# A change to a kernel

A Trainium2 kernel in raw Bass. Each change is traced through the code before it is run; then its result is given, and at the end why.

## The inputs

From the reference program:

~~~python
kernel_name = 'mk_flamingo_gated_d1_seqx_r2_279a30'
~~~

The reference program's inputs, by name, type and shape:

~~~text
x: float32 [8, 512, 512]
ctx_1024: float32 [8, 512, 512]
mask_SxS2_bk1: bool [512, 512]
g_xattn: float32 [1]
g_ffn: float32 [1]
L0_xattn_q_w: float32 [512, 512]
L0_xattn_q_b: float32 [512]
L0_xattn_k_w: float32 [512, 512]
L0_xattn_k_b: float32 [512]
L0_xattn_v_w: float32 [512, 512]
L0_xattn_v_b: float32 [512]
L0_xattn_o_w: float32 [512, 512]
L0_xattn_o_b: float32 [512]
L0_ffn_W_r: float32 [512, 512]
L0_ffn_W_k: float32 [512, 512]
L0_ffn_W_v: float32 [512, 512]
L0_ffn_mu_r: float32 [512]
L0_ffn_mu_k: float32 [512]
~~~

## The kernel

This version passes the check below. Parts that the changes do not touch are left out, as marked.

~~~python
from contextlib import ExitStack
import concourse.bass as bass
from concourse import mybir
F32 = mybir.dt.float32
F32R = mybir.dt.float32r
BF16 = mybir.dt.bfloat16
U8 = mybir.dt.uint8
I32 = mybir.dt.int32
ALU = mybir.AluOpType
ACT = mybir.ActivationFunctionType
P = 128
B, S, D = 8, 512, 512
NH, HD = 16, 32
CH = D // P
TT = S // P
GH = P // HD
GROUPS = NH // GH
TILES = GH * TT
EPS = 1e-5
SCALE = 1.0 / float(HD) ** 0.5
# ... lines 21 to 41 stand in the diff
def build(nc, x, ctx_in, mask, g_xattn, g_ffn, wq, bq, wk, bk, wv, bv, wo, bo, wr, wkk, wvv, mur, muk, ident_d, out, ctx_dram):
    keep = ExitStack()
    stage1 = ExitStack()
    stage2 = ExitStack()
    def sem(name):
        return keep.enter_context(nc.semaphore(name))
    def sb(stack, name, shape, dt=F32):
        return stack.enter_context(nc.sbuf_tensor(name, shape, dt))
    with keep:
        banks = [keep.enter_context(nc.psum_tensor(f"bank{i}", [P, 512], F32)) for i in range(8)]
# ... lines 52 to 54 left out
        bq_col = sb(keep, "bq_col", [P, CH])
        bq_neg = sb(keep, "bq_neg", [P, CH])
        bk_col = sb(keep, "bk_col", [P, CH])
        mur_col = sb(keep, "mur_col", [P, CH])
        muk_col = sb(keep, "muk_col", [P, CH])
        bv_row = sb(keep, "bv_row", [P, D])
        tgbo = sb(keep, "tgbo", [P, D])
        w1_hi = [sb(stage1, f"w{n}_hi", [P, CH, D], F32R) for n in "qkv"]
        w1_lo = [sb(stage1, f"w{n}_lo", [P, CH, D], F32R) for n in "qkv"]
        act_hi = [sb(stage1, f"{n}T_hi", [P, CH, S], F32R) for n in ("x", "c")]
        act_lo = [sb(stage1, f"{n}T_lo", [P, CH, S], F32R) for n in ("x", "c")]
        nat = [sb(stage1, f"{n}_nat", [P, TT, D]) for n in ("x", "c")]
# ... lines 67 to 69 left out
        v_sb = sb(stage1, "v_sb", [P, TT, D])
        pT = sb(stage1, "pT", [P, GH, TT, S])
        neg_s = sb(stage1, "neg_s", [P, SM_RING, S])
        probs = sb(stage1, "probs", [P, P_RING, S])
        mask_big = sb(stage1, "mask_big", [P, TT, S], BF16)
        negmax = sb(stage1, "negmax", [P, TILES])
        den = sb(stage1, "den", [P, 2, TILES])
        rden = sb(stage1, "rden", [P, TILES])
        rden_rep = sb(stage1, "rden_rep", [P, TT, GH, HD])
        ctx_sb = sb(stage1, "ctx_sb", [P, 2, S])
        stats = sb(stage1, "stats", [P, TT, 6])
        mv = sb(stage1, "mv", [P, TT, 2])
        var_eps = sb(stage1, "var_eps", [P, TT])
        newton = sb(stage1, "newton", [P, TT])
        rstd = sb(stage1, "rstd", [P, TT])
        mask_u8 = probs[:].rearrange("p r k -> p (r k)").bitcast(U8)[:, 0:TT * S].rearrange("p (t k) -> p t k", t=TT)
        stage1.close()
        w2_hi = [sb(stage2, f"w2{n}_hi", [P, CH, D], F32R) for n in "okrv"]
        w2_lo = [sb(stage2, f"w2{n}_lo", [P, CH, D], F32R) for n in "okrv"]
        w2_raw = sb(stage2, "w2_raw", [P, 2, CH, D])
        c_raw = sb(stage2, "c_raw", [P, 2, CH, UNIT])
        x_in = sb(stage2, "x_in", [P, 2, UM, D])
        x1 = sb(stage2, "x1", [P, 2, UM, D])
        o_sb = sb(stage2, "o_sb", [P, 2, UM, D])
        c_hi = sb(stage2, "c_hi", [P, CH, UNIT], F32R)
        c_lo = sb(stage2, "c_lo", [P, CH, UNIT], F32R)
        xh = sb(stage2, "xh", [P, UM, D])
        xT = sb(stage2, "xT", [P, 2, CH, 1 + UNIT])
        diff = sb(stage2, "diff", [P, CH, UNIT])
        mix = [sb(stage2, f"mix_{n}", [P, CH, UNIT]) for n in "kr"]
        mix_hi = [sb(stage2, f"mix_{n}_hi", [P, CH, UNIT], F32R) for n in "kr"]
        mix_lo = [sb(stage2, f"mix_{n}_lo", [P, CH, UNIT], F32R) for n in "kr"]
        relu = sb(stage2, "relu", [P, UM, D])
        kact = sb(stage2, "kact", [P, UM, D])
        kact_hi = sb(stage2, "kact_hi", [P, CH, UNIT], F32R)
        kact_lo = sb(stage2, "kact_lo", [P, CH, UNIT], F32R)
        recept = sb(stage2, "recept", [P, UM, D])
# ... lines 107 to 112 left out
        s_bank, pt_bank, pv_bank, side_bank = banks[0:2], banks[2:4], banks[4], banks[5:8]
# ... lines 114 to 117 left out
        mask_ld = sem("mask_ld")
        w_ld = [sem(f"w_ld{n}") for n in range(3)]
        consts = sem("consts")
        mask_done = sem("mask_done")
        w_hi_done, w_lo_done = sem("w_hi_done"), sem("w_lo_done")
        x_ld, c_ld = sem("x_ld"), sem("c_ld")
        bn_done, mv_done, pool_chain, xhat_done = sem("bn_done"), sem("mv_done"), sem("pool_chain"), sem("xhat_done")
        side_mm, side_hi, side_done = sem("side_mm"), sem("side_hi"), sem("side_done")
        stacked = [sem("stacked0"), sem("stacked1")]
        s_mm, s_min, p_exp, p_tr = sem("s_mm"), sem("s_min"), sem("p_exp"), sem("p_tr")
        pt_out = [sem("pt_out_dve"), sem("pt_out_act")]
        rden_calc, rden_ready = sem("rden_calc"), sem("rden_ready")
        ctx_st = [sem("ctx_st0"), sem("ctx_st1")]
# ... lines 131 to 140 left out
        relu_done, kact_done, kacthi_done, kactlo_done, recept_done = (
            sem("relu_done"), sem("kact_done"), sem("kacthi_done"), sem("kactlo_done"), sem("recept_done"))
        y_done, o_done = sem("y_done"), sem("o_done")
        out_st = [sem("out_st0"), sem("out_st1")]
        def side_no(b, item):
            if b is None:
                return PROLOGUE.index(item)
            order = ORDER_LAST if isinstance(b, int) and b == B - 1 else ORDER
            return b * SIDE_PER_BATCH + len(PROLOGUE) + order.index(item)
        def side_bank_of(b, item):
            if b is None:
                return side_bank[PROLOGUE.index(item) % SIDE_BANKS]
            order = ORDER_LAST if isinstance(b, int) and b == B - 1 else ORDER
            return side_bank[(len(PROLOGUE) + order.index(item)) % SIDE_BANKS]
        def hi_no(b, item):
# ... lines 156 to 167 stand in the diff
            return b * 2 + g // 2 + 1
        def is_last(b):
            return isinstance(b, int) and b == B - 1
        def tile_no(b, c, i):
            return b * (GROUPS * TILES) + (c * TILES + i)
        def where(c, i):
            c, i = c + i // TILES, i % TILES
            return c % 2, i // TT, i % TT
        def blocks(bank):
            return bank[:].rearrange("p (a t) -> p a t", a=TT)
        def apart(engine):
            engine.sem_inc(unused, 1)
        block = keep.enter_context(nc.Block())
        @block.sync
        def _(sp):
            def load_nat(b):
                sp.dma_start(nat[0][:], x[bass.ds(b * S, S), :].rearrange("(t p) c -> p t c", p=P)).then_inc(x_ld, 16)
                sp.dma_start(nat[1][:], ctx_in[bass.ds(b * S, S), :].rearrange("(t p) c -> p t c", p=P)).then_inc(c_ld, 16)
# ... lines 186 to 193 left out
            sp.dma_start(gates[:, 0:1], g_xattn.to_broadcast([P, 1])).then_inc(small_ld, 16)
            sp.dma_start(gates[:, 1:2], g_ffn.to_broadcast([P, 1])).then_inc(small_ld, 16)
            sp.dma_start(bv_row[:], bv.to_broadcast([P, D])).then_inc(small_ld, 16)
            sp.dma_start(tgbo[:], bo.to_broadcast([P, D])).then_inc(small_ld, 16)
            sp.dma_start(mask_u8, mask.rearrange("(t p) k -> p t k", p=P)).then_inc(mask_ld, 16)
            load_w(2, wv)
            def stack_group(b, kind, n):
                which = "QK".index(kind)
                dst = stack[n % 2][which]
                sp.wait_ge(side_hi, hi_no(b, (kind, n)) + 1)
                apart(sp)
                for r in ((0, 1), (0, 2))[which]:
                    for j in range(GH):
                        sp.dma_start(dst[HD * r:HD * r + HD, j, :].bitcast(F32),
                                     qk_hi[which][HD * j:HD * j + HD, :].bitcast(F32)).then_inc(
                            stacked[n % 2], 16)
                sp.wait_ge(side_done, done(side_no(b, (kind, n))))
                apart(sp)
                r = (2, 1)[which]
                for j in range(GH):
                    sp.dma_start(dst[HD * r:HD * r + HD, j, :].bitcast(F32),
                                 qk_lo[which][HD * j:HD * j + HD, :].bitcast(F32)).then_inc(
                        stacked[n % 2], 16)
            stack_group(None, "Q", 0)
# ... lines 218 to 235 stand in the diff
                        load_nat(b + 1)
                    if c == 2 and is_last(b):
                        sp.wait_ge(side_mm, side_no(b, ("K", 3)) + 1)
                        apart(sp)
                        for n, w in enumerate((wo, wkk, wr, wvv)):
                            if n >= 2:
                                sp.wait_ge(w2_lo_done, n - 1)
                            sp.dma_start(w2_raw[:, n % 2], w.rearrange("(a p) e -> p a e", p=P)).then_inc(w2_ld[n % 2], 16)
            with sp.Fori(0, B - 1) as b:
# ... lines 245 to 251 stand in the diff
                sp.dma_start(x_in[:, h], x[bass.ds(b * S + h * UNIT, UNIT), :].rearrange(
                    "(m p) c -> p m c", p=P)).then_inc(x2_ld[h], 16)
            load_unit(0, 0)
            load_unit(0, 1)
            def step2(b, h):
                if not is_last(b):
                    sp.wait_ge(c2_lo, b * 2 + h + 1)
                    apart(sp)
# ... lines 260 to 266 stand in the diff
            with sp.Fori(0, B - 1) as b:
                step2(b, 0)
                step2(b, 1)
# ... lines 270 to 289 stand in the diff
                        pe.wait_ge(xhat_done, of * TT + n + 1)
                    else:
                        pe.wait_ge(c_ld, of * 16 + 16)
                    rows = nat[n // TT][:, n % TT, :]
                    for a in range(CH):
# ... lines 295 to 314 stand in the diff
                    pe.wait_ge(stacked[slot], stack_uses(b, c + i // TILES) * STACK_DMAS * 16)
                pe.wait_ge(s_min, tile_no(b, c, i) + 1)
                nc.tensor.matmul(s_bank[i % S_BANKS][:], stack[slot][0][:, j, q * P:(q + 1) * P],
# ... lines 318 to 333 stand in the diff
                        head = c * GH + j
                        nc.tensor.matmul(pv_bank[j * HD:(j + 1) * HD, :], v_sb[:, a, head * HD:(head + 1) * HD],
                                         pT[:, j, a, :], start=(a == 0), stop=(a == TT - 1))
            pe.wait_ge(ident_ld, 16)
# ... lines 338 to 345 stand in the diff
                for c in range(GROUPS):
# ... lines 347 to 357 stand in the diff
            def o_proj(b, h):
                u = b * 2 + h
                pe.wait_ge(c2_lo, u + 1)
                pe.wait_ge(x1_done, u * UM)
                for m in range(UM):
                    three_terms(o_bank[m][:], c_hi, c_lo, w2_hi[0], w2_lo[0],
# ... lines 364 to 370 stand in the diff
                        mm = nc.tensor.transpose(k_bank[m][:, a * P:(a + 1) * P], xh[:, m, a * P:(a + 1) * P], ident[:])
                    mm.then_inc(t_mm, 1)
            def k_proj(b, h):
                pe.wait_ge(mixlo_done[0], b * 2 + h + 1)
                for m in range(UM):
                    for half in range(2):
                        n = 2 * m + half
                        mm = three_terms(k_bank[m][:, half * UNIT:(half + 1) * UNIT], w2_hi[1], w2_lo[1],
                                         mix_hi[0], mix_lo[0], lambda w, a: w[:, a, n * P:(n + 1) * P],
                                         lambda r, a: r[:, a, :])
                    mm.then_inc(k_mm, 1)
# ... lines 382 to 395 stand in the diff
            pe.wait_ge(w2_lo_done, 4)
            o_proj(0, 0)
            o_proj(0, 1)
            transposes(0, 0)
            def step2(b, h):
# ... lines 401 to 404 left out
                elif not is_last(b):
                    transposes(b + 1, 0)
                v_proj(b, h)
                if not is_last(b):
                    o_proj(b + 1, h)
            with pe.Fori(0, B - 1) as b:
                step2(b, 0)
                step2(b, 1)
            step2(B - 1, 0)
# ... lines 414 to 427 stand in the diff
                    return
                if kind in "QK":
                    if n == 4:
                        act.wait_ge(stacked[1], stack_uses(b, 3) * STACK_DMAS * 16)
# ... lines 432 to 438 stand in the diff
                    nc.scalar.copy(act_hi[n // TT][:, :, t * P:(t + 1) * P], blocks(bank)).then_inc(side_hi, 1)
                if kind in "QK":
                    which = "QK".index(kind)
# ... lines 442 to 451 stand in the diff
                k = i % TILES
                nc.scalar.activation(probs[:, i % P_RING, :], neg_s[:, i % SM_RING, :], ACT.Exp,
                                     bias=negmax[:, k:k + 1], scale=-1.0,
                                     accum_out=den[:, g, k:k + 1]).then_inc(p_exp, 1)
            def probs_out(b, c, i):
                _, j, q = where(c, i)
                act.wait_ge(p_tr, tile_no(b, c, i) + 1 + P_RING)
                nc.scalar.copy(pT[:, j, :, q * P:(q + 1) * P], blocks(pt_bank[i % 2])).then_inc(pt_out[1], 1)
            split_w(0)
# ... lines 461 to 483 stand in the diff
            def context_hi(b, h):
                act.wait_ge(c2_ld[h], b * 16 + 16)
                act.wait_ge(o_mm, (b * 2 + h) * UM)
                nc.scalar.copy(c_hi[:], c_raw[:, h]).then_inc(c2_hi, 1)
            def xT_out(b, h):
                u = b * 2 + h
                if h == 1:
                    act.wait_ge(xT_done, u * UM)
                    nc.scalar.copy(xT[:, 1, :, 0:1], xT[:, 0, :, UNIT:UNIT + 1]).then_inc(carry_done, 1)
                for m in range(UM):
                    act.wait_ge(t_mm, u * UM + m + 1)
                    nc.scalar.copy(xT[:, h, :, 1 + m * P:1 + (m + 1) * P], blocks(k_bank[m])).then_inc(xT_done, 1)
            def mixed_hi(b, h, n):
                act.wait_ge(mix_done[n], (b * 2 + h + 1) * CH)
                nc.scalar.copy(mix_hi[n][:], mix[n][:]).then_inc(mixhi_done[n], 1)
# ... lines 499 to 513 stand in the diff
                if not (h and is_last(b)):
                    nb, nh = (b, 1) if h == 0 else (b + 1, 0)
                    xT_out(nb, nh)
                    mixed_hi(nb, nh, 0)
                    mixed_hi(nb, nh, 1)
# ... lines 519 to 523 left out
            with act.Fori(0, B - 1) as b:
                step2(b, 0)
                step2(b, 1)
            step2(B - 1, 0)
# ... lines 528 to 535 stand in the diff
                                               in1=w1_hi[n][:], op0=ALU.mult, op1=ALU.subtract).then_inc(w_lo_done, 1)
            def layer_stats(b):
                dve.wait_ge(x_ld, b * 16 + 16)
                dve.wait_ge(mv_done, b * TT)
                dve.wait_ge(xhat_done, b * TT)
                for t in range(TT):
                    nc.vector.bn_stats(stats[:, t, :], nat[0][:, t, :]).then_inc(bn_done, 1)
                for t in range(TT):
# ... lines 544 to 555 stand in the diff
                    w, t = n // TT, slice(n % TT * P, (n % TT + 1) * P)
                    nc.vector.tensor_tensor(act_lo[w][:, :, t], blocks(bank), act_hi[w][:, :, t],
                                            ALU.subtract).then_inc(side_done, 1)
                if kind in "QK":
                    which = "QK".index(kind)
                    bias = (bq_neg, bk_col)[which][:, n % 4:n % 4 + 1]
# ... lines 562 to 573 stand in the diff
                                               3e38, ALU.add, ALU.min, negmax[:, k:k + 1]).then_inc(s_min, 1)
            def probs_out(b, c, i):
                _, j, q = where(c, i)
                dve.wait_ge(p_tr, tile_no(b, c, i) + 1 + P_RING)
                nc.vector.tensor_copy(pT[:, j, :, q * P:(q + 1) * P], blocks(pt_bank[i % 2])).then_inc(pt_out[0], 1)
# ... lines 579 to 585 stand in the diff
                nc.vector.tensor_copy(rden_rep[:], src).then_inc(rden_ready, 1)
            layer_stats(0)
            dve.wait_ge(consts, 2)
            nc.vector.tensor_scalar(tgbo[:], tgbo[:], tg[:, 0:1], None, ALU.mult).then_inc(consts, 1)
            split_w(0)
# ... lines 591 to 600 stand in the diff
            def batch(b):
                for c in range(GROUPS):
# ... lines 603 to 610 stand in the diff
                            layer_stats(b + 1)
                        if is_last(b) and c == GROUPS - 1 and i in (2, 5, 8, 11):
                            n = (i - 2) // 3
                            dve.wait_ge(w2_hi_done, n + 1)
# ... lines 615 to 621 stand in the diff
            def context_lo(b, h):
                dve.wait_ge(c2_hi, b * 2 + h + 1)
                nc.vector.tensor_tensor(c_lo[:], c_raw[:, h], c_hi[:], ALU.subtract).then_inc(c2_lo, 1)
            def residual1(b, h):
# ... lines 626 to 632 stand in the diff
                                                   in1=x_in[:, h, m], op0=ALU.mult, op1=ALU.add).then_inc(x1_done, 1)
                dve.wait_ge(mv2_done, u * UM)
                dve.wait_ge(xh_done, u * UM)
                for m in range(UM):
# ... lines 637 to 642 left out
            def mixes(b, h):
# ... lines 644 to 647 left out
                dve.wait_ge(mix_done[1], u * CH)
                nc.vector.tensor_tensor(diff[:], xT[:, h, :, 1:1 + UNIT], xT[:, h, :, 0:UNIT],
                                        ALU.subtract).then_inc(diff_done, 1)
                dve.wait_ge(diff_done, u + 1)
                for n, mu in ((0, muk_col), (1, mur_col)):
                    dve.wait_ge(mixlo_done[n], u)
                    for a in range(CH):
                        nc.vector.scalar_tensor_tensor(out=mix[n][:, a], in0=diff[:, a], scalar=mu[:, a:a + 1],
                                                       in1=xT[:, h, a, 0:UNIT], op0=ALU.mult,
                                                       op1=ALU.add).then_inc(mix_done[n], 1)
# ... lines 658 to 661 left out
            def step2(b, h):
                u = b * 2 + h
                more = not (h and is_last(b))
                nb, nh = (b, 1) if h == 0 else (b + 1, 0)
# ... lines 666 to 672 stand in the diff
                                                   op0=ALU.max, op1=ALU.mult).then_inc(kact_done, 1)
                dve.wait_ge(kacthi_done, u + 1)
                nc.vector.tensor_tensor(kact_lo[:].rearrange("p a t -> p (a t)"), kact[:].rearrange("p m d -> p (m d)"),
                                        kact_hi[:].rearrange("p a t -> p (a t)"), ALU.subtract).then_inc(kactlo_done, 1)
                if not is_last(b):
# ... lines 678 to 687 stand in the diff
            nc.vector.memset(xT[:, 0, :, 0:1], 0.0).then_inc(mask_done, 1)
            dve.wait_ge(mask_done, 2)
            context_lo(0, 0)
            dve.wait_ge(consts, 3)
# ... lines 692 to 695 left out
            with dve.Fori(0, B - 1) as b:
                step2(b, 0)
                step2(b, 1)
            step2(B - 1, 0)
# ... lines 700 to 706 stand in the diff
                def link(ins):
                    n[0] += 1
                    ins.then_inc(sem_, 1)
                    pool.wait_ge(sem_, base + n[0])
                    apart(pool)
                link(nc.gpsimd.tensor_scalar(ve, var, EPS, None, ALU.add))
                link(nc.gpsimd.tensor_scalar(t.bitcast(I32), ve.bitcast(I32), -0.5, RSQRT_MAGIC, ALU.mult, ALU.add))
                link(nc.gpsimd.tensor_copy(y, t))
                for _ in range(NEWTON):
                    link(nc.gpsimd.tensor_tensor(t, y, y, ALU.mult))
                    link(nc.gpsimd.tensor_tensor(t, t, ve, ALU.mult))
                    link(nc.gpsimd.tensor_scalar(t, t, -0.5, 1.5, ALU.mult, ALU.add))
                    link(nc.gpsimd.tensor_tensor(y, y, t, ALU.mult))
            def normalise(b):
                pool.wait_ge(mv_done, (b + 1) * TT)
                apart(pool)
                inverse_root(b * CHAIN, pool_chain, mv[:, :, 1], var_eps[:], rstd[:], newton[:])
                for t in range(TT):
                    nc.gpsimd.tensor_scalar(nat[0][:, t, :], nat[0][:, t, :], mv[:, t, 0:1], rstd[:, t:t + 1],
                                            ALU.subtract, ALU.mult).then_inc(xhat_done, 1)
            normalise(0)
            with pool.Fori(0, B - 1) as b:
                normalise(b + 1)
            def add_bias(b, h):
                pool.wait_ge(x2_ld[h], b * 16 + 16)
                nc.gpsimd.tensor_tensor(x_in[:, h], x_in[:, h], tgbo[:, None, :].to_broadcast([P, UM, D]),
                                        ALU.add).then_inc(xb_done, 1)
            def normalise2(b, h):
# ... lines 735 to 740 left out
                for m in range(UM):
                    nc.gpsimd.tensor_scalar(xh[:, m], x1[:, h, m], mv2[:, m, 0:1], rstd2[:, m:m + 1],
                                            ALU.subtract, ALU.mult).then_inc(xh_done, 1)
            def step2(b, h):
                u = b * 2 + h
                if not (h and is_last(b)):
# ... lines 747 to 753 stand in the diff
            add_bias(0, 1)
            normalise2(0, 0)
            with pool.Fori(0, B - 1) as b:
                step2(b, 0)
                step2(b, 1)
            step2(B - 1, 0)
            step2(B - 1, 1)
def kernel(x, ctx_1024, mask_SxS2_bk1, g_xattn, g_ffn, L0_xattn_q_w, L0_xattn_q_b, L0_xattn_k_w, L0_xattn_k_b,
# ... lines 762 to 766 left out
    def turned(w):
        return np.ascontiguousarray(np.asarray(w).T)
    def columns(v):
        return np.ascontiguousarray(np.asarray(v).reshape(CH, P).T)
    def row(v):
        return np.asarray(v).reshape(1, -1)
    arrays = {
        "x": np.asarray(x).reshape(B * S, D),
        "ctx": np.asarray(ctx_1024).reshape(B * S, D),
# ... lines 776 to 786 left out
    args = [nc.dram_tensor(name, a.shape, mybir.dt.from_np(a.dtype), kind="ExternalInput").ap()
            for name, a in arrays.items()]
    out = nc.dram_tensor("out", (B * S, D), F32, kind="ExternalOutput").ap()
    ctx_dram = nc.dram_tensor("ctx_dram", (B * D, S), F32, kind="Internal").ap()
    build(nc, *args, out, ctx_dram)
    result = run_bass_kernel_spmd(nc, [arrays], core_ids=[0])
    return result.results[0]["out"].reshape(B, S, D)
~~~

## The check

Each version is built for the chip and then run in the instruction-level simulator with its race detector on. The run must end, and the outputs must be finite and agree with the reference within bounds. A version can fail by a data race, a semaphore race, a deadlock, NaN or inf, wrong values, a read of memory that it has not written, or a refusal by the build. The simulator fills memory that was never written with NaN and refuses most reads of bytes that still belong to an earlier tile.

## Change 1, to the kernel above

~~~diff
--- before.py
+++ after.py
@@ -21,21 +21,35 @@
 MASKED = 2.0 ** 100
 RSQRT_MAGIC = float(0x5F3759DF)
 NEWTON = 3
-SIDE_AT = [
-    {0: [("Q", 1)], 1: [("K", 1)], 4: [("V", 0)], 7: [("V", 1)], 10: [("V", 2)], 13: [("V", 3)], 16: [("R", 0)]},
-    {0: [("Q", 2)], 1: [("K", 2)], 16: [("R", 1)]},
-    {0: [("Q", 3)], 1: [("K", 3)]} | {4 + n: [("T", n)] for n in range(8)} | {16: [("R", 2)]},
-    {0: [("Q", 4)], 1: [("K", 4)], 16: [("R", 3)]},
+PARTS = 3
+END = TILES + 1
+def parts(kind, n, first, steps=(0, 1, 2)):
+    return {first + at: [(kind, n, part)] for part, at in enumerate(steps)}
+PE_SIDE = [
+    parts("Q", 1, 0) | parts("K", 1, 3) | parts("V", 2, 9, (0, 3, 7)),
+    parts("Q", 2, 0) | parts("K", 2, 3) | parts("V", 3, 9, (0, 3, 7)),
+    parts("Q", 3, 0) | parts("K", 3, 3) | {s: [("T", n, 0)] for n, s in enumerate((6, 8, 9, 10, 12, 13, 14, 16))},
+    parts("Q", 4, 0) | parts("K", 4, 3) | parts("V", 0, 6) | parts("V", 1, 10, (0, 2, 6)),
 ]
-PROLOGUE = [("T", n) for n in range(8)] + [("Q", 0), ("K", 0)]
-NEXT_BATCH = [("T", n) for n in range(8)] + [("Q", 4), ("K", 4)]
-ORDER = [item for c in range(GROUPS) for step in range(TILES + 1) for item in SIDE_AT[c].get(step, [])]
+OUT_SIDE = [
+    {3: [("Q", 1)], 6: [("K", 1)], END: [("V", 2)]},
+    {2: [("R", 0)], 3: [("Q", 2)], 6: [("K", 2)], END: [("V", 3)]},
+    {2: [("R", 1)], 3: [("Q", 3)], 6: [("K", 3)]}
+    | {s + 1: [("T", n)] for n, s in enumerate((6, 8, 9, 10, 12, 13, 14, 16))},
+    {2: [("R", 2)], 3: [("Q", 4)], 6: [("K", 4)], 9: [("V", 0)], END: [("V", 1), ("R", 3)]},
+]
+PROLOGUE = [("T", n) for n in range(8)] + [("Q", 0), ("K", 0), ("V", 0), ("V", 1)]
+NEXT_BATCH = [("T", n) for n in range(8)] + [("Q", 4), ("K", 4), ("V", 0), ("V", 1)]
+ORDER = [item for c in range(GROUPS) for item in
+         [i[:2] for step in range(END) for i in PE_SIDE[c].get(step, []) if i[2] == 0] + [("R", c)]]
 ORDER_LAST = [item for item in ORDER if item not in NEXT_BATCH]
 SIDE_BANKS = 3
 SIDE_PER_BATCH = len(ORDER)
-HI_PER_BATCH = len([i for i in ORDER if i[0] != "V"])
+HI_PER_BATCH, HI_PROLOGUE = (len([i for i in items if i[0] != "V"]) for items in (ORDER, PROLOGUE))
 assert SIDE_PER_BATCH % SIDE_BANKS == 0
 SM_RING, P_RING, S_BANKS = 4, 4, 2
+HEAD = 1
+DMA_HEAD = 16
 STACK_DMAS = 6 * GH
 UNIT = 256
 UM = UNIT // P
@@ -156,12 +170,11 @@
             if b is None:
                 return PROLOGUE.index(item)
             order = [i for i in (ORDER_LAST if isinstance(b, int) and b == B - 1 else ORDER) if i[0] != "V"]
-            return b * HI_PER_BATCH + len(PROLOGUE) + order.index(item)
+            return b * HI_PER_BATCH + HI_PROLOGUE + order.index(item)
         def done(number):
             return number + 1 + SIDE_BANKS
-        def items(b, c, step):
-            last = isinstance(b, int) and b == B - 1
-            return [i for i in SIDE_AT[c].get(step, []) if not (last and i in NEXT_BATCH)]
+        def listed(table, b, c, step):
+            return [i for i in table[c].get(step, []) if not (is_last(b) and i[:2] in NEXT_BATCH)]
         def previous_r(b, c):
             return done(side_no(b, ("R", c - 1))) if c else b * SIDE_PER_BATCH + len(PROLOGUE) + SIDE_BANKS
         def stack_uses(b, g):
@@ -218,18 +231,18 @@
             stack_group(None, "K", 0)
             def batch(b):
                 for c in range(GROUPS):
-                    for step in range(TILES + 1):
-                        for kind, n in items(b, c, step):
+                    for step in range(END + 1):
+                        for kind, n in listed(OUT_SIDE, b, c, step):
                             if kind == "Q":
-                                sp.wait_ge(s_mm, tile_no(b, c, 0))
+                                sp.wait_ge(s_mm, tile_no(b, c, 0) + HEAD)
                                 apart(sp)
                             if kind in "QK":
                                 stack_group(b, kind, n)
                             if kind == "R":
                                 sp.wait_ge(side_done, done(side_no(b, (kind, n))))
                                 apart(sp)
-                                sp.dma_start(ctx_dram[bass.ds(b * D + c * P, P), :], ctx_sb[:, c % 2, :]).then_inc(
-                                    ctx_st[c % 2], 16)
+                                sp.dma_start(ctx_dram[bass.ds(b * D + n * P, P), :], ctx_sb[:, n % 2, :]).then_inc(
+                                    ctx_st[n % 2], 16)
                     if c == 0 and not is_last(b):
                         sp.wait_ge(side_mm, b * SIDE_PER_BATCH + len(PROLOGUE))
                         apart(sp)
@@ -245,7 +258,7 @@
                 batch(b)
             batch(B - 1)
             for s in range(2):
-                sp.wait_ge(ctx_st[s], 16 * 2 * B)
+                sp.wait_ge(ctx_st[s], 16 * 2 * B + DMA_HEAD)
             def load_unit(b, h):
                 sp.dma_start(c_raw[:, h], ctx_dram[bass.ds(b * D, D), :].rearrange("(a p) t -> p a t", p=P)[
                     :, :, h * UNIT:(h + 1) * UNIT]).then_inc(c2_ld[h], 16)
@@ -260,7 +273,7 @@
                     sp.wait_ge(x1_done, (b * 2 + h + 1) * UM)
                     apart(sp)
                     load_unit(b + 1, h)
-                sp.wait_ge(o_done, b * 2 + h + 1)
+                sp.wait_ge(o_done, b * 2 + h + 1 + HEAD)
                 apart(sp)
                 sp.dma_start(out[bass.ds(b * S + h * UNIT, UNIT), :].rearrange("(m p) c -> p m c", p=P),
                              o_sb[:, h]).then_inc(out_st[h], 16)
@@ -270,20 +283,24 @@
             step2(B - 1, 0)
             step2(B - 1, 1)
             for s in range(2):
-                sp.wait_ge(out_st[s], 16 * B)
+                sp.wait_ge(out_st[s], 16 * B + DMA_HEAD)
         @block.tensor
         def _(pe):
-            def three_terms(dst, w_hi, w_lo, r_hi, r_lo, lhs, rhs):
-                terms = [(w_hi, r_lo), (w_lo, r_hi), (w_hi, r_hi)]
-                for n, (left, right) in enumerate(terms):
-                    for a in range(CH):
-                        mm = nc.tensor.matmul(dst, lhs(left, a), rhs(right, a), start=(n == 0 and a == 0),
-                                              stop=(n == 2 and a == CH - 1))
+            def one_term(part, dst, w_hi, w_lo, r_hi, r_lo, lhs, rhs):
+                left, right = ((w_hi, r_lo), (w_lo, r_hi), (w_hi, r_hi))[part]
+                for a in range(CH):
+                    mm = nc.tensor.matmul(dst, lhs(left, a), rhs(right, a), start=(part == 0 and a == 0),
+                                          stop=(part == PARTS - 1 and a == CH - 1))
                 return mm
-            def side(b, c, kind, n):
+            def three_terms(*operands):
+                for part in range(PARTS):
+                    mm = one_term(part, *operands)
+                return mm
+            def side(b, kind, n, part):
                 item = (kind, n)
                 bank = side_bank_of(b, item)
-                pe.wait_ge(side_done, side_no(b, item) + 1)
+                if part == 0:
+                    pe.wait_ge(side_done, side_no(b, item) + 1)
                 if kind == "T":
                     of = 0 if b is None else b + 1
                     if n < TT:
@@ -295,20 +312,27 @@
                         mm = nc.tensor.transpose(bank[:, a * P:(a + 1) * P], rows[:, a * P:(a + 1) * P], ident[:])
                 if kind in "QK":
                     which = "QK".index(kind)
-                    if n in (0, 4):
+                    if n in (0, 4) and part == 0:
                         pe.wait_ge(side_done, done(side_no(b, ("T", TT * which + TT - 1))))
                     cols = slice((n % 4) * P, (n % 4 + 1) * P)
-                    mm = three_terms(bank[:], w1_hi[which], w1_lo[which], act_hi[which], act_lo[which],
-                                     lambda w, a: w[:, a, cols], lambda r, a: r[:, a, :])
+                    mm = one_term(part, bank[:], w1_hi[which], w1_lo[which], act_hi[which], act_lo[which],
+                                  lambda w, a: w[:, a, cols], lambda r, a: r[:, a, :])
                 if kind == "V":
-                    mm = three_terms(bank[:], act_hi[1], act_lo[1], w1_hi[2], w1_lo[2],
-                                     lambda w, a: w[:, a, n * P:(n + 1) * P], lambda r, a: r[:, a, :])
+                    share = 2 * PARTS * CH // PARTS
+                    for at in range(part * share, (part + 1) * share):
+                        k, term, a = at // (PARTS * CH), at // CH % PARTS, at % CH
+                        keys = 2 * (n % 2) + k
+                        left, right = ((act_hi[1], w1_lo[2]), (act_lo[1], w1_hi[2]), (act_hi[1], w1_hi[2]))[term]
+                        mm = nc.tensor.matmul(bank[:, k * UNIT:(k + 1) * UNIT], left[:, a, keys * P:(keys + 1) * P],
+                                              right[:, a, n // 2 * UNIT:(n // 2 + 1) * UNIT],
+                                              start=(term == 0 and a == 0), stop=(term == PARTS - 1 and a == CH - 1))
                 if kind == "R":
-                    pe.wait_ge(rden_ready, b * GROUPS + c + 1)
+                    pe.wait_ge(rden_ready, b * GROUPS + n + 1 + HEAD)
                     for q in range(TT):
                         mm = nc.tensor.transpose(bank[:, q * P:(q + 1) * P],
                                                  rden_rep[:, q].rearrange("p j d -> p (j d)"), ident[:])
-                mm.then_inc(side_mm, 1)
+                if kind in "TR" or part == PARTS - 1:
+                    mm.then_inc(side_mm, 1)
             def scores(b, c, i):
                 slot, j, q = where(c, i)
                 if i % TILES == 0:
@@ -318,16 +342,14 @@
                                  stack[slot][1][:, j, :], start=True, stop=True).then_inc(s_mm, 1)
             def transpose_probs(b, c, i):
                 pe.wait_ge(p_exp, tile_no(b, c, i) + 1 + SM_RING)
-                pe.wait_ge(pt_out[i % 2], b * (GROUPS * TILES // 2) + (c * TILES + i) // 2)
+                pe.wait_ge(pt_out[i % 2], b * (GROUPS * TILES // 2) + (c * TILES + i) // 2 + HEAD)
                 for a in range(TT):
                     mm = nc.tensor.transpose(pt_bank[i % 2][:, a * P:(a + 1) * P],
                                              probs[:, i % P_RING, a * P:(a + 1) * P], ident[:])
                 mm.then_inc(p_tr, 1)
             def context(b, c):
                 for s in range(2):
-                    pe.wait_ge(pt_out[s], (b * GROUPS + c + 1) * (TILES // 2))
-                if c == 0:
-                    pe.wait_ge(side_done, done(side_no(b, ("V", TT - 1))))
+                    pe.wait_ge(pt_out[s], (b * GROUPS + c + 1) * (TILES // 2) + HEAD)
                 pe.wait_ge(side_done, previous_r(b, c))
                 for a in range(TT):
                     for j in range(GH):
@@ -338,8 +360,10 @@
             for kind, n in PROLOGUE:
                 if kind in "QK":
                     pe.wait_ge(w_lo_done, 1 + "QK".index(kind))
-                side(None, 0, kind, n)
-            pe.wait_ge(w_lo_done, 3)
+                if kind == "V":
+                    pe.wait_ge(w_lo_done, 3)
+                for part in range(1 if kind == "T" else PARTS):
+                    side(None, kind, n, part)
             for i in range(2):
                 scores(0, 0, i)
             def batch(b):
@@ -347,11 +371,13 @@
                     for i in range(TILES):
                         if not (is_last(b) and c == GROUPS - 1 and i + 2 >= TILES):
                             scores(b, c, i + 2)
-                        for kind, n in items(b, c, i):
-                            side(b, c, kind, n)
+                        for kind, n, part in listed(PE_SIDE, b, c, i):
+                            side(b, kind, n, part)
                         transpose_probs(b, c, i)
+                    for kind, n, part in listed(PE_SIDE, b, c, TILES):
+                        side(b, kind, n, part)
                     context(b, c)
-                    side(b, c, "R", c)
+                    side(b, "R", c, 0)
             with pe.Fori(0, B - 1) as b:
                 batch(b)
             batch(B - 1)
@@ -364,7 +390,7 @@
                                 lambda w, a: w[:, a, m * P:(m + 1) * P], lambda r, a: r[:, a, :]).then_inc(o_mm, 1)
             def transposes(b, h):
                 u = b * 2 + h
-                pe.wait_ge(kact_done, u * UM)
+                pe.wait_ge(kact_done, u * UM + HEAD)
                 for m in range(UM):
                     pe.wait_ge(xh_done, u * UM + m + 1)
                     for a in range(CH):
@@ -382,14 +408,14 @@
             def r_proj(b, h):
                 u = b * 2 + h
                 pe.wait_ge(mixlo_done[1], u + 1)
-                pe.wait_ge(recept_done, u * UM)
+                pe.wait_ge(recept_done, u * UM + HEAD)
                 for m in range(UM):
                     three_terms(r_bank[m][:], mix_hi[1], mix_lo[1], w2_hi[2], w2_lo[2],
                                 lambda w, a: w[:, a, m * P:(m + 1) * P], lambda r, a: r[:, a, :]).then_inc(r_mm, 1)
             def v_proj(b, h):
                 u = b * 2 + h
-                pe.wait_ge(kactlo_done, u + 1)
-                pe.wait_ge(y_done, u * UM)
+                pe.wait_ge(kactlo_done, u + 1 + HEAD)
+                pe.wait_ge(y_done, u * UM + HEAD)
                 for m in range(UM):
                     three_terms(v_bank[m][:], kact_hi, kact_lo, w2_hi[3], w2_lo[3],
                                 lambda w, a: w[:, a, m * P:(m + 1) * P], lambda r, a: r[:, a, :]).then_inc(v_mm, 1)
@@ -414,14 +440,13 @@
             step2(B - 1, 1)
         @block.scalar
         def _(act):
-            act.sem_inc(p_exp, SM_RING)
             act.wait_ge(small_ld, 16 * 8)
             nc.scalar.activation(tg[:], gates[:], ACT.Tanh).then_inc(consts, 1)
             nc.scalar.mul(bq_neg[:], bq_col[:], -SCALE).then_inc(consts, 1)
             def split_w(n):
                 act.wait_ge(w_ld[n], 16)
                 nc.scalar.mul(w1_hi[n][:], pT[:, n], -SCALE if n == 0 else 1.0).then_inc(w_hi_done, 1)
-            def side(b, c, kind, n):
+            def side(b, kind, n):
                 item = (kind, n)
                 bank = side_bank_of(b, item)
                 if kind == "V":
@@ -432,7 +457,7 @@
                     elif n:
                         act.wait_ge(stacked[(n - 1) % 2], stack_uses(b, n - 1) * STACK_DMAS * 16)
                 if kind == "R":
-                    act.wait_ge(ctx_st[c % 2], (b * 2 + c // 2) * 16)
+                    act.wait_ge(ctx_st[n % 2], (b * 2 + n // 2) * 16 + DMA_HEAD)
                 act.wait_ge(side_mm, side_no(b, item) + 1)
                 if kind == "T":
                     t = n % TT
@@ -442,10 +467,10 @@
                     bias = (bq_neg, bk_col)[which][:, n % 4:n % 4 + 1]
                     nc.scalar.activation(qk_hi[which][:], bank[:], ACT.Identity, bias=bias).then_inc(side_hi, 1)
                 if kind == "R":
-                    nc.scalar.copy(ctx_sb[:, c % 2, :], bank[:]).then_inc(side_hi, 1)
+                    nc.scalar.copy(ctx_sb[:, n % 2, :], bank[:]).then_inc(side_hi, 1)
             def exp(b, c, i):
                 if i == TILES:
-                    act.wait_ge(rden_ready, b * GROUPS + c)
+                    act.wait_ge(rden_ready, b * GROUPS + c + HEAD)
                 act.wait_ge(s_min, tile_no(b, c, i) + 1 + S_BANKS)
                 act.wait_ge(p_tr, tile_no(b, c, i) + 1)
                 g = (c + i // TILES) % 2
@@ -461,23 +486,25 @@
             for kind, n in PROLOGUE:
                 if (kind, n) == ("T", TT):
                     split_w(1)
-                side(None, 0, kind, n)
-            split_w(2)
+                if (kind, n) == ("Q", 0):
+                    split_w(2)
+                side(None, kind, n)
             exp(0, 0, 0)
             def batch(b):
                 for c in range(GROUPS):
                     for i in range(TILES):
                         if not (is_last(b) and c == GROUPS - 1 and i + 1 >= TILES):
                             exp(b, c, i + 1)
-                        for kind, n in items(b, c, i):
-                            side(b, c, kind, n)
+                        for kind, n in listed(OUT_SIDE, b, c, i):
+                            side(b, kind, n)
                         if i % 2:
                             probs_out(b, c, i)
                         if is_last(b) and c == GROUPS - 1 and i in (2, 5, 8, 11):
                             n = (i - 2) // 3
                             act.wait_ge(w2_ld[n % 2], 16 * (n // 2 + 1))
                             nc.scalar.copy(w2_hi[n][:], w2_raw[:, n % 2]).then_inc(w2_hi_done, 1)
-                    side(b, c, "R", c)
+                    for kind, n in listed(OUT_SIDE, b, c, END):
+                        side(b, kind, n)
             with act.Fori(0, B - 1) as b:
                 batch(b)
             batch(B - 1)
@@ -499,15 +526,15 @@
             def step2(b, h):
                 u = b * 2 + h
                 for m in range(UM):
-                    act.wait_ge(kact_done, u * UM)
+                    act.wait_ge(kact_done, u * UM + HEAD)
                     act.wait_ge(k_mm, u * UM + m + 1)
                     nc.scalar.activation(relu[:, m], k_bank[m][:], ACT.Relu).then_inc(relu_done, 1)
-                act.wait_ge(kact_done, (u + 1) * UM)
+                act.wait_ge(kact_done, (u + 1) * UM + HEAD)
                 nc.scalar.copy(kact_hi[:].rearrange("p a t -> p (a t)"),
                                kact[:].rearrange("p m d -> p (m d)")).then_inc(kacthi_done, 1)
                 if not is_last(b):
                     context_hi(b + 1, h)
-                act.wait_ge(y_done, u * UM)
+                act.wait_ge(y_done, u * UM + HEAD)
                 for m in range(UM):
                     act.wait_ge(r_mm, u * UM + m + 1)
                     nc.scalar.activation(recept[:, m], r_bank[m][:], ACT.Sigmoid).then_inc(recept_done, 1)
@@ -528,8 +555,6 @@
             step2(B - 1, 1)
         @block.vector
         def _(dve):
-            dve.sem_inc(s_min, S_BANKS)
-            dve.sem_inc(side_done, SIDE_BANKS)
             def split_w(n):
                 dve.wait_ge(w_hi_done, n + 1)
                 nc.vector.scalar_tensor_tensor(out=w1_lo[n][:], in0=pT[:, n], scalar=-SCALE if n == 0 else 1.0,
@@ -544,12 +569,15 @@
                     dve.wait_ge(bn_done, b * TT + t + 1)
                     apart(dve)
                     nc.vector.bn_aggr(mv[:, t, :], stats[:, t, :]).then_inc(mv_done, 1)
-            def side(b, c, kind, n):
+            def side(b, kind, n):
                 item = (kind, n)
                 bank = side_bank_of(b, item)
                 if kind == "V":
                     dve.wait_ge(side_mm, side_no(b, item) + 1)
-                    nc.vector.tensor_tensor(v_sb[:, n, :], bank[:], bv_row[:], ALU.add).then_inc(side_done, 1)
+                    cols = slice(n // 2 * UNIT, (n // 2 + 1) * UNIT)
+                    nc.vector.tensor_tensor(v_sb[:, 2 * (n % 2):2 * (n % 2) + 2, cols],
+                                            bank[:].rearrange("p (k e) -> p k e", k=2),
+                                            bv_row[:, None, cols].to_broadcast([P, 2, UNIT]), ALU.add).then_inc(side_done, 1)
                     return
                 dve.wait_ge(side_hi, hi_no(b, item) + 1)
                 if kind == "T":
@@ -562,12 +590,12 @@
                     nc.vector.scalar_tensor_tensor(out=qk_lo[which][:], in0=bank[:], scalar=bias, in1=qk_hi[which][:],
                                                    op0=ALU.add, op1=ALU.subtract).then_inc(side_done, 1)
                 if kind == "R":
-                    nc.vector.tensor_tensor(ctx_sb[:, c % 2, :], pv_bank[:], ctx_sb[:, c % 2, :],
+                    nc.vector.tensor_tensor(ctx_sb[:, n % 2, :], pv_bank[:], ctx_sb[:, n % 2, :],
                                             ALU.mult).then_inc(side_done, 1)
             def mask_and_min(b, c, i):
                 _, _, q = where(c, i)
                 k = i % TILES
-                dve.wait_ge(s_mm, tile_no(b, c, i) + 1)
+                dve.wait_ge(s_mm, tile_no(b, c, i) + 1 + HEAD)
                 dve.wait_ge(p_exp, tile_no(b, c, i) + 1)
                 apart(dve)
                 nc.vector.tensor_tensor_reduce(neg_s[:, i % SM_RING, :], s_bank[i % S_BANKS][:], mask_big[:, q, :], 1.0,
@@ -579,7 +607,7 @@
             def reciprocals(b, c):
                 g = b * GROUPS + c
                 dve.wait_ge(p_exp, (g + 1) * TILES + SM_RING)
-                dve.wait_ge(rden_ready, g)
+                dve.wait_ge(rden_ready, g + HEAD)
                 nc.vector.reciprocal(rden[:], den[:, c % 2, :]).then_inc(rden_calc, 1)
                 dve.wait_ge(rden_calc, g + 1)
                 src = rden[:].rearrange("p (j q) -> p q j", j=GH)[:, :, :, None].to_broadcast([P, TT, GH, HD])
@@ -591,10 +619,11 @@
             for kind, n in PROLOGUE:
                 if (kind, n) == ("T", TT):
                     split_w(1)
-                side(None, 0, kind, n)
-            dve.wait_ge(mask_ld, 16)
-            nc.vector.tensor_scalar(mask_big[:], mask_u8, MASKED, None, ALU.mult).then_inc(mask_done, 1)
-            split_w(2)
+                if (kind, n) == ("V", 0):
+                    dve.wait_ge(mask_ld, 16)
+                    nc.vector.tensor_scalar(mask_big[:], mask_u8, MASKED, None, ALU.mult).then_inc(mask_done, 1)
+                    split_w(2)
+                side(None, kind, n)
             dve.wait_ge(mask_done, 1)
             for i in range(2):
                 mask_and_min(0, 0, i)
@@ -603,8 +632,8 @@
                     for i in range(TILES):
                         if not (is_last(b) and c == GROUPS - 1 and i + 2 >= TILES):
                             mask_and_min(b, c, i + 2)
-                        for kind, n in items(b, c, i):
-                            side(b, c, kind, n)
+                        for kind, n in listed(OUT_SIDE, b, c, i):
+                            side(b, kind, n)
                         if i % 2 == 0:
                             probs_out(b, c, i)
                         if c == 1 and i == 8 and not is_last(b):
@@ -615,7 +644,8 @@
                             nc.vector.tensor_tensor(w2_lo[n][:], w2_raw[:, n % 2], w2_hi[n][:],
                                                     ALU.subtract).then_inc(w2_lo_done, 1)
                     reciprocals(b, c)
-                    side(b, c, "R", c)
+                    for kind, n in listed(OUT_SIDE, b, c, END):
+                        side(b, kind, n)
             with dve.Fori(0, B - 1) as b:
                 batch(b)
             batch(B - 1)
@@ -626,7 +656,7 @@
                 u = b * 2 + h
                 dve.wait_ge(xb_done, u + 1)
                 if not (isinstance(b, int) and b == 0):
-                    dve.wait_ge(o_done, u - 1)
+                    dve.wait_ge(o_done, u - 1 + HEAD)
                 for m in range(UM):
                     dve.wait_ge(o_mm, u * UM + m + 1)
                     nc.vector.scalar_tensor_tensor(out=x1[:, h, m], in0=o_bank[m][:], scalar=tg[:, 0:1],
@@ -666,7 +696,7 @@
                 if more:
                     residual1(nb, nh)
                 mixed_lo(b, h, 1)
-                dve.wait_ge(kactlo_done, u)
+                dve.wait_ge(kactlo_done, u + HEAD)
                 for m in range(UM):
                     dve.wait_ge(relu_done, u * UM + m + 1)
                     nc.vector.scalar_tensor_tensor(out=kact[:, m], in0=k_bank[m][:], scalar=0.0, in1=relu[:, m],
@@ -678,10 +708,10 @@
                     context_lo(b + 1, h)
                 if more:
                     mixes(nb, nh)
-                dve.wait_ge(out_st[h], b * 16)
+                dve.wait_ge(out_st[h], b * 16 + DMA_HEAD)
                 for m in range(UM):
                     dve.wait_ge(v_mm, u * UM + m + 1)
-                    dve.wait_ge(recept_done, u * UM + m + 1)
+                    dve.wait_ge(recept_done, u * UM + m + 1 + HEAD)
                     nc.vector.scalar_tensor_tensor(out=o_sb[:, h, m], in0=v_bank[m][:], scalar=tg[:, 1:2],
                                                    in1=recept[:, m], op0=ALU.mult, op1=ALU.mult).then_inc(y_done, 1)
             dve.wait_ge(c2_ld[0], 16)
@@ -700,7 +730,12 @@
             step2(B - 1, 1)
         @block.gpsimd
         def _(pool):
-            pool.sem_inc(p_tr, P_RING)
+            for ring, length in ((side_done, SIDE_BANKS), (s_min, S_BANKS), (p_exp, SM_RING), (p_tr, P_RING)):
+                pool.sem_inc(ring, length)
+            for signal in (s_mm, *pt_out, rden_ready, kact_done, y_done, recept_done, kactlo_done, o_done):
+                pool.sem_inc(signal, HEAD)
+            for signal in (*ctx_st, *out_st):
+                pool.sem_inc(signal, DMA_HEAD)
             CHAIN = 3 + 4 * NEWTON
             def inverse_root(base, sem_, var, ve, y, t):
                 n = [0]
@@ -747,7 +782,7 @@
                     normalise2(*((b, 1) if h == 0 else (b + 1, 0)))
                 if not is_last(b):
                     add_bias(b + 1, h)
-                pool.wait_ge(y_done, (u + 1) * UM)
+                pool.wait_ge(y_done, (u + 1) * UM + HEAD)
                 nc.gpsimd.tensor_tensor(o_sb[:, h], o_sb[:, h], x1[:, h], ALU.add).then_inc(o_done, 1)
             pool.wait_ge(consts, 3)
             add_bias(0, 0)
~~~

### Trace

1. Hunks in order.
 - Tables: `SIDE_AT` becomes `PE_SIDE` (three parts per item) and `OUT_SIDE`. `PROLOGUE` gains V0 and V1. `HEAD`, `DMA_HEAD` and `END` are new.
 - Numbering: `hi_no` uses `HI_PROLOGUE`; `items` becomes `listed`.
 - SP: the new step range, R stores indexed by n, waits on `s_mm`, `ctx_st`, `o_done`, `out_st` raised.
 - PE: `one_term`, V split by key pair and column half in one side bank, raised waits, V wait dropped from `context`, side work at step 16.
 - ACT: head increment removed, `split_w(2)` earlier, R later.
 - DVE: head increments removed, new V output shape, mask and `split_w(2)` before V0, R later.
 - Pool: all head increments on 4 rings, 10 compute signals and 4 DMA semaphores.

2. Numbering. `ORDER`: c0 Q1,K1,V2,R0 (0-3); c1 Q2,K2,V3,R1 (4-7); c2 Q3,K3,T0-T7,R2 (8-18); c3 Q4,K4,V0,V1,R3 (19-23). That is 24, divisible by 3; the prologue has 12, so banks repeat each batch. Dictionary keys do not collide (V2 and V3 at 9,12,16; V0 at 6,7,8 and V1 at 10,12,16; T at 6,8,9,10,12,13,14,16 beside 0-5). `HI_PROLOGUE`=10, `HI_PER_BATCH`=20. The last batch keeps 12 items, in order.

3. Does `OUT_SIDE` retire items in that order? c0: Q1@3, K1@6, V2@17. c1: R0@2, Q2@3, K2@6, V3@17. c2: R1@2, Q3, K3, T at 7,9,10,11,13,14,15,17. c3: R2@2, Q4@3, K4@6, V0@9, then V1 and R3 at 17. It equals `ORDER`. ACT and DVE run 0-15 then `END`=17; no entry is at 16. SP runs `range(END + 1)`, so 17 is included.

4. Could the bank waits deadlock? PE item k waits for item k-3. T3 at PE step 10 needs T0, retired at 7; T7 at 16 needs T4, retired at 13. K4 at c3 step 3 needs T7, retired at c2 `END` after PE step 16. V0 at c3 step 6 needs R2, retired at step 2; R3 needs K4, retired at 6. Next batch's V2 at step 9 needs R3 from the previous `END`. Scores of group c+1, issued at i=14, need K(c+1), whose parts end at step 5 and which retires at 6. No item waits forward.

5. V arithmetic and PSUM bits. `share`=2*3*4//3=8. at 0-11 is k=0, 12-23 is k=1; each has terms 0,1,2 with a=0..3. Start fires at at=0 and 12. Does the second start destroy k=0? The Trainium skill's PSUM page says a first matmul clears the bank's written bits, not data, and k=0 has no later accumulation. Nothing else enters that bank between V parts: steps 9,12,16 or 10,12,16 contain no other side item. `side_mm` rises only at part 2.

6. V shapes. V0/V1 give columns 0-255 for keys 0-1 and 2-3; V2/V3 give 256-511. The DVE output is [P,2,256], the bank view [P,2,256], `bv_row[:, None, cols].to_broadcast([P, 2, UNIT])` the same. One PSUM input, SBUF output: legal.

7. Does `context` read `v_sb` too early once its V wait is gone? c=0 waits for 24b+15, so every item through the preceding V1 and R3 is done. c=1 waits for R0. c=2, first reader of columns 256 and up, waits `done(R1)`, after V2 and V3. Overwrites: next V0/V1 retire in c3 after `side_mm` on matmuls issued behind `context(b,1)`; the TensorE page keeps matmul completion in program order. V2 of the next batch is likewise behind `context(b,3)`.

8. R is late. `pv_bank`: `context(b,c)` still waits `previous_r`. `rden_rep`: `reciprocals(b,c)` at `END` follows DVE's R(c-1) at step 2, which followed `side_hi` after PE read it. `ctx_sb`: R2 waits `ctx_st[0]` at (2b+1)*16+16, which needs R0's store, issued by SP in c1. In the last batch SP stays in the `w2_raw` loop until DVE c3 i=5; R2 and R3 on ACT need only the R0 and R1 stores, already issued. No cycle.

9. Heads. Could `s_mm` ≥ 2 be met by two PE increments without the pool's? Pool executes all `sem_inc` before `normalise(0)`, whose `.then_inc(xhat_done, 1)` gates PE's first transpose. PE's first `side_done` ≥ 1 is also pool-only. Therefore every PE increment, and every ACT/DVE ring or signal increment (all behind `side_mm` or later), follows all heads. `rden_ready` ≥ 1 before the first reciprocal, `ctx_st` ≥ 16 before R0 and `o_done` ≥ 1 have the pool as the only possible source or follow it.

10. Shifts. `s_mm`: SP and DVE raised. `pt_out`: both PE waits. `rden_ready`: PE, ACT, DVE. `kact_done`: PE, ACT twice. `y_done`: PE, ACT, pool. `recept_done`: PE, DVE. `kactlo_done`: PE, DVE. `o_done`: SP, DVE. `ctx_st`, `out_st`: inner and final. Waits in left-out lines cannot be examined. The DMA page asks that a DMA semaphore be 0 at first DMA use, while `ctx_st` and `out_st` start at 16 here. The count still cannot let a wait pass early: each slot's next store follows the prior store's wait on ACT or DVE, so one DMA per semaphore is in flight. Whether a tool objects to the nonzero start is not shown; it remains as a risk.

11. Prologue. ACT runs `split_w(2)` before Q0, with `w_ld[2]` issued before SP's stacks. DVE runs it before V0, after retiring K0, and PE waits `w_lo_done` 3 before V0. `pT[:, 2]` is first overwritten by `probs_out`, after p_tr, after V0. The mask bytes in `probs` are read by DVE before the `s_min` increments that release `exp(0,0,0)`. That closes both aliases.

12. Input reuse. T0 of c2 step 6 follows K3 and V3 on PE, and ACT overwrites `act_hi` only after T0's `side_mm`. V0/V1 of the next batch read `act_hi[1]` after K4's part-0 wait for T7. `load_nat(b + 1)` waits 24b+12, covering the previous T7. The last batch's `w2_raw` load waits for K3, behind V3. `qk_hi` is protected by the `stacked` waits, whose counts do not change.

13. Weighing. No definite fault is found. The riskiest new access is `context(b, 2)` reading `v_sb` columns 256-383 without a V wait, closed by `pe.wait_ge(side_done, previous_r(b, c))`. The residual risk is the pre-incremented DMA semaphores and the shared initial increments, ordered by `xhat_done`. The forecast is a pass.

Verdict before the run: it passes the check (chance of passing: 82 in 100).

### Result

The version passed the check.

## Why change 1 passed

A near version deadlocked:

~~~text
DeadlockException: Deadlock detected!
simulate(): machine quiescent with 8 timeline(s) still parked — deadlock:
  Core 0: ACT waits for DVE, DVE waits for ACT.
  The program has branches, so an instruction said to be still to come may never run.
  Core 0: ACT is stuck at I-3303 (EventSemaphore, just before kernel.py:478): s_min (Sem123) is 8 and must be >= 9. DVE I-6129 (ISA, kernel.py:601) adds 1 on each pass of its loop, and DVE is stuck in that loop at I-4325; 125 more instructions would add to it.
[cut]
~~~

From that version to this one:

~~~diff
--- before.py
+++ after.py
@@ -46,5 +46,5 @@
 SIDE_BANKS = 3
 SIDE_PER_BATCH = len(ORDER)
-HI_PER_BATCH = len([i for i in ORDER if i[0] != "V"])
+HI_PER_BATCH, HI_PROLOGUE = (len([i for i in items if i[0] != "V"]) for items in (ORDER, PROLOGUE))
 assert SIDE_PER_BATCH % SIDE_BANKS == 0
 SM_RING, P_RING, S_BANKS = 4, 4, 2
@@ -171,5 +171,5 @@
                 return PROLOGUE.index(item)
             order = [i for i in (ORDER_LAST if isinstance(b, int) and b == B - 1 else ORDER) if i[0] != "V"]
-            return b * HI_PER_BATCH + len(PROLOGUE) + order.index(item)
+            return b * HI_PER_BATCH + HI_PROLOGUE + order.index(item)
         def done(number):
             return number + 1 + SIDE_BANKS
~~~

The fragile place is the `side_hi` numbering. ACT returns from a V item before any `side_hi` increment, since only T, Q, K and R copies carry it. The new `PROLOGUE` has 12 items, two of them V, so ACT raises `side_hi` by 10 there. `return b * HI_PER_BATCH + HI_PROLOGUE + order.index(item)` starts from 10, so Q1 of batch 0 waits for 11, which ACT reaches with Q1.

The near version started from `len(PROLOGUE)`, 12. Both `dve.wait_ge(side_hi, hi_no(b, item) + 1)` and SP's matching wait then ask for 13 at Q1. DVE meets it at c=0, step 3, after masking tiles 0 to 5: `s_min` is 2 + 6 = 8, the printed value. ACT retires Q1 (11), then at step 5 calls exp for tile 6, which needs 6 + 1 + 2 = 9, the printed threshold. K1 is at ACT step 6, so `side_hi` stays at 11 and each engine waits on the other. The printed part of the message gives DVE's instruction and that DVE waits for ACT, not the semaphore; that it is this wait follows from the count of 8, because this is the only DVE wait on ACT between the masking of tiles 5 and 6 that is not yet met.

The kernel before the change was safe because its `PROLOGUE` held no V item, making both counts 10. The rule comes from the code: an expected count must number exactly the increments made.

The trace in hindsight. The forecast was right. Step 2 decided it with "`HI_PROLOGUE`=10, `HI_PER_BATCH`=20", both correct on recount, and step 3 confirmed the order. The trace did not carry the 10 into the `side_hi` waits, where the near version broke.

Step 1 is false in "10 compute signals": `s_mm`, two `pt_out`, `rden_ready`, `kact_done`, `y_done`, `recept_done`, `kactlo_done` and `o_done` make 9. Its "three parts per item" is also too broad: the Q, K and V items have three parts in `PE_SIDE`, but each T item has one.

Step 10 said that waits in left-out lines could not be examined. The pass shows that they do no harm in the simulator, and that the checker accepts `ctx_st` and `out_st`, raised by SP's DMAs, starting at 16 here. It does not settle the Trainium skill's DMA rule that such a semaphore be 0 at first DMA use; a chip run is not run.

To carry over. When items that skip a semaphore's increment are moved into a prologue, recount the prologue's increments of that semaphore separately and work out the first wait of batch 0, rather than using the length of the item list.
